# Iterated slot attention with GRU updates and a top-two mixture-of-experts layer

A Trainium2 kernel in raw Bass, and a series of changes to it. Each change is traced through the code, then its result is given.

The kernel processes 32 batches in four passes of eight, and each pass runs three attention iterations over 1500 context tokens followed by an eight-expert feed-forward layer mixed from two experts per slot row. SP issues the loads, stores and transposing DMAs; the PE does matmuls and transposes into PSUM; the scalar engine does activations and copies; the vector engine does reductions, splits and mixing; Pool computes normalisation factors and scales context rows. Float32 operands of the expert matmuls are split into F16 high and low halves and multiplied as three products. A prologue stages 16 weight tiles through the four slots of `stage`, two of them in `early` and two over `hidden`, and the next pass's context is mostly prepared during the expert loop. Each engine runs its own queue, and semaphores, counted per pass with `nth` in the pass loops, order the hand-overs between engines.

## The inputs

The reference program's inputs, by name, type and shape:

~~~text
x: float32 [32, 56, 128]
ctx_1024: float32 [32, 1500, 128]
L0_xattn_Wq: float32 [128, 128]
L0_xattn_Wk: float32 [128, 128]
L0_xattn_Wv: float32 [128, 128]
L0_xattn_gru_wih: float32 [384, 128]
L0_xattn_gru_whh: float32 [384, 128]
L0_xattn_gru_bih: float32 [384]
L0_xattn_gru_bhh: float32 [384]
L0_xattn_slot_norm_w: float32 [128]
L0_xattn_input_norm_w: float32 [128]
L0_ffn_router_w: float32 [8, 128]
L0_ffn_w1: float32 [8, 512, 128]
L0_ffn_w2: float32 [8, 128, 512]
~~~

## The kernel

This version passes the check below. Parts that the changes do not touch are left out, as marked.

~~~python
from contextlib import ExitStack
import numpy as np
import concourse.bass as bass
from concourse import mybir
from concourse.alu_op_type import AluOpType as ALU
ACT = mybir.ActivationFunctionType
F32, F16 = mybir.dt.float32, mybir.dt.float16
AX_X = mybir.AxisListType.X
BATCH, SLOTS, D = 32, 56, 128
TOKENS = 1500
TP = 125
TPE = TP + 1
CHUNKS = TOKENS // TP
HALF = CHUNKS // 2
HI, LO = 0, 1
ITERS = 3
PAIR = 8
NPAIR = BATCH // PAIR
GROUP = 2
NG = PAIR // GROUP
GW = GROUP * SLOTS
PW = PAIR * SLOTS
ROWS = 2 * SLOTS
RT = PW // ROWS
STEPS = ITERS * PAIR
GSTEPS = ITERS * NG
RAW = 3
BANK = 512
TILE_TURNS = 2 * BANK // D
CTILES = 2 * CHUNKS // TILE_TURNS
EXPERTS, HIDDEN = 8, 512
HC = HIDDEN // D
CH = EXPERTS * HC
DOWN_LAG = CTILES
HRING = 4
PADW = PW + D - ROWS
WTILES = EXPERTS
SCALE = float(D) ** -0.5
CTX_UP, QK_UP, ATTN_UP, W_UP = 64.0, 64.0, 2.0 ** 15, 64.0
EPS_RMS, EPS_ATTN, EPS_LN = 1e-6, 1e-6, 1e-5
DMA = 16
XDMA_ROWS = 112
def slot_attention_moe(nc, x, ctx, wq, wk, wv, wih, whh, bih, bhh, slot_w, input_w, router, w1, w2, out):
    with ExitStack() as stack:
        def sb(name, shape, dt=F32):
            return stack.enter_context(nc.sbuf_tensor(name, shape, dt))
        def psum(name, shape):
            return stack.enter_context(nc.psum_tensor(name, shape, F32))
        def sem(name):
            return stack.enter_context(nc.semaphore(name))
# ... lines 51 to 80 left out
        row_rstd = sb("row_rstd", [ROWS, RT])
        ycols = sb("ycols", [128, PW])
        ycols16 = sb("ycols16", [128, 2, PW], F16)
        hidden = sb("hidden", [128, HRING, 2, PADW], F16)
        w1_t = sb("w1_t", [128, 2, EXPERTS, HIDDEN], F16)
        w2_t = sb("w2_t", [128, 2, EXPERTS, HIDDEN], F16)
        router_raw = sb("router_raw", [EXPERTS, D])
        router_t = sb("router_t", [128, EXPERTS])
        early = soft[:, :, :, :].rearrange("p r c k -> p (r c k)")
        spare_stage = hidden[:, :, :, :].rearrange("p r h w -> p (r h w)").bitcast(F32)
        stage = [early[:, s * HC * D:(s + 1) * HC * D].rearrange("p (c d) -> p c d", c=HC) for s in range(2)]
        stage += [spare_stage[:, s * HC * D:(s + 1) * HC * D].rearrange("p (c d) -> p c d", c=HC) for s in range(2)]
        STAGES = len(stage)
        gru_raw = early[:, 2 * HC * D:2 * HC * D + 6 * D].rearrange("p (g d) -> p g d", d=D)
        wih_t = early[:, 2 * HC * D + 6 * D:2 * HC * D + 9 * D]
        wq_sb = sb("wq_sb", [128, D])
        wk_sb = sb("wk_sb", [128, D])
        wv_sb = sb("wv_sb", [128, D])
        wx_t = sb("wx_t", [128, 3 * D])
        wh_t = sb("wh_t", [128, 3 * D])
        wqk = sb("wqk", [128, D])
        vec_raw = sb("vec_raw", [8, D])
# ... lines 103 to 124 left out
        rs_m = sb("rs_m", [ROWS, RT])
        mix = sb("mix", [ROWS, RT, EXPERTS])
        score_ps = psum("score_ps", [128, 4, 512])
        upd_ps = psum("upd_ps", [128, 2, 512])
        gru_ps = psum("gru_ps", [128, 2, 512])
        Q_COLS, QT_COLS, SSQ_COL = slice(0, D), slice(D, D + GW), slice(D + GW, D + GW + 1)
        consts_ready = sem("consts_ready")
        wq_loaded, wk_loaded, wv_loaded = sem("wq_loaded"), sem("wk_loaded"), sem("wv_loaded")
        vec_loaded, gruw_loaded, router_loaded = sem("vec_loaded"), sem("gruw_loaded"), sem("router_loaded")
        stage_loaded = [sem(f"stage_loaded{s}") for s in range(4)]
        ctx_loaded = [sem(f"ctx_loaded{r}") for r in range(RAW)]
        x_loaded, out_stored = sem("x_loaded"), sem("out_stored")
        setup_mm, setup_copied = sem("setup_mm"), sem("setup_copied")
        wtile_turned, wtile_copied = sem("wtile_turned"), sem("wtile_copied")
        squared, ssq_ready, ctx_scaled = sem("squared"), sem("ssq_ready"), sem("ctx_scaled")
        rows_hi_ready, rows_ready, ctx_turned = sem("rows_hi_ready"), sem("rows_ready"), sem("ctx_turned")
        cols_turned = [sem(f"cols_turned{b}") for b in range(PAIR)]
        cols_by_dve, cols_by_act = sem("cols_by_dve"), sem("cols_by_act")
        scores_ready, max_ready, shift_ready = sem("scores_ready"), sem("max_ready"), sem("shift_ready")
# ... lines 144 to 166 left out
        LN_PER = 3
        LNT_PER = 2 * RT
        assert NG == RT and GW == ROWS
        def ln_tile(t):
            return RT + t + 1
        def tile_done_at(n):
            t, rest = divmod(n - LAG - GROUP - 1, GROUP)
            t -= GSTEPS - NG
            return t if 0 <= t < RT and rest == 0 else None
        def nth(i, per, n):
            return i * per + n
        def wait(eng, semaphore, value):
            eng.wait_ge(semaphore, value)
        def wait_reuse(eng, semaphore, i, per, n):
            if n >= 1:
                eng.wait_ge(semaphore, nth(i, per, n))
        class Chain:
            def __init__(self, eng, semaphore):
                self.eng, self.semaphore, self.base, self.count = eng, semaphore, 0, 0
            def enter(self, base):
                self.base, self.count = base, 0
            def link(self, ins):
                self.count += 1
                ins.then_inc(self.semaphore, 1)
                self.eng.wait_ge(self.semaphore, self.base + self.count)
        PRODUCTS = ((HI, HI), (HI, LO), (LO, HI))
        LAST = GSTEPS - 1
        FIRST_TILES = (RT - 1) * ROWS
        def gate_bank(gs):
            return score_ps[:, 0] if gs == LAST else gru_ps[:, 0]
        LAG = 3
        PREP = PAIR + 2
        EARLY = 2
        QUERIES_AT, TURN_Q_AT = 5 * HC + 1, 6 * HC + 3
        def early_at(n):
            b, rest = divmod(n - STEPS, GROUP)
            return b if 0 <= b < EARLY and rest == 0 else None
        ROUNDS = STEPS + LAG + 1
        def gates_at(n):
            gs, rest = divmod(n - LAG - 1, GROUP)
            return gs if 0 <= gs < GSTEPS and rest == 0 else None
        def slots_at(n):
            return gates_at(n - 1)
        def queries_at(n):
            m, rest = divmod(n + 2, GROUP)
            return m if rest == 0 and NG <= m < GSTEPS else None
        def up_home(n):
            return (score_ps if n % 4 < 2 else upd_ps)[:, n % 2, 0:PW]
        def cand_home(gs):
            return upd_ps[:, gs % 2, 2 * GW:3 * GW]
        def z_cand_home(gs):
            return upd_ps[:, gs % 2, 3 * GW:4 * GW]
        def squares(b):
            return ctx_cols[0:TP, b].rearrange("p h c d -> p (h c d)").bitcast(F32)\
                .rearrange("p (c d) -> p c d", c=CHUNKS)
        def cols_tile(b, t):
            flat = ctx_cols[:, b].rearrange("p h c d -> p (h c d)").bitcast(F32)
            return flat[:, t * BANK:(t + 1) * BANK]
        def raw_uses(b):
            return len(range(b % RAW, PAIR, RAW))
        def batch_of(i, b):
            return i * PAIR + b
        block = stack.enter_context(nc.Block())
        @block.sync
        def _(sp):
            def load_ctx(j, b):
                r = b % RAW
                src = ctx[batch_of(j, b):batch_of(j, b) + 1].rearrange("o (p c) d -> p (o c) d", c=CHUNKS)
                if b >= RAW:
                    wait(sp, rows_ready, nth(j, PAIR, b - RAW + 1))
                elif j > 0:
                    wait(sp, rows_ready, nth(j, PAIR, b + RAW * (raw_uses(b) - 1) + 1 - PAIR))
                sp.dma_start(ctx_raw[0:XDMA_ROWS, r], src[0:XDMA_ROWS]).then_inc(ctx_loaded[r], DMA)
                sp.dma_start(ctx_raw[XDMA_ROWS:TP, r], src[XDMA_ROWS:TP]).then_inc(ctx_loaded[r], DMA)
            def turn_ctx(j, b):
                wait(sp, rows_ready, nth(j, PAIR, b + 1))
                sp.dma_start(ctx_cols[:, b].rearrange("p h c d -> p (h c) d"),
                             ctx_rows[:, b].rearrange("p h c d -> p (h c d)"), transpose=True)\
                    .then_inc(cols_turned[b], DMA)
            def rows_of(t, j):
                return t[j * PAIR:(j + 1) * PAIR].rearrange("(t b) k d -> (b k) t d", b=2)
            load_ctx(0, 0)
            sp.dma_start(x_in[:], rows_of(x, 0)).then_inc(x_loaded, DMA)
            sp.dma_start(wq_sb[:], wq).then_inc(wq_loaded, DMA)
            sp.dma_start(wk_sb[:], wk).then_inc(wk_loaded, DMA)
            sp.dma_start(vec_raw[0:3, :], bih.rearrange("(g d) -> g d", d=D)).then_inc(vec_loaded, DMA)
            sp.dma_start(vec_raw[3:6, :], bhh.rearrange("(g d) -> g d", d=D)).then_inc(vec_loaded, DMA)
            sp.dma_start(vec_raw[6:7, :], slot_w.rearrange("(g d) -> g d", d=D)).then_inc(vec_loaded, DMA)
            sp.dma_start(vec_raw[7:8, :], input_w.rearrange("(g d) -> g d", d=D)).then_inc(vec_loaded, DMA)
            sp.dma_start(wv_sb[:], wv).then_inc(wv_loaded, DMA)
            sp.dma_start(gru_raw[:, 0:3, :], wih.rearrange("(g p) d -> p g d", p=128)).then_inc(gruw_loaded, DMA)
            sp.dma_start(gru_raw[:, 3:6, :], whh.rearrange("(g p) d -> p g d", p=128)).then_inc(gruw_loaded, DMA)
            sp.dma_start(router_raw[:], router).then_inc(router_loaded, DMA)
            load_ctx(0, 1)
            load_ctx(0, 2)
            zeros = hidden[0:128 - TP, :, :, :].rearrange("p r h w -> p (r h w)")[:, 0:2 * CHUNKS * D]
            sp.wait_ge(zeros_ready, 1)
            sp.dma_start(ctx_rows[TP:128].rearrange("p b h c d -> p b (h c d)"),
                         zeros.unsqueeze(1).to_broadcast([128 - TP, PAIR, 2 * CHUNKS * D])).then_inc(pads_filled, DMA)
            def load_weights(t):
                if t >= STAGES:
                    sp.wait_ge(wtile_turned, t - STAGES + 1)
                if t < WTILES:
                    src = w1[t].rearrange("(c p) d -> p c d", p=128)
                else:
                    src = w2[t - WTILES].rearrange("d (c p) -> d c p", p=128)
                sp.dma_start(stage[t % STAGES], src).then_inc(stage_loaded[t % STAGES], DMA)
            load_weights(0)
            load_weights(1)
            sp.wait_ge(pads_filled, DMA)
            load_weights(2)
            load_weights(3)
            for k in range(1, PAIR):
                if k + RAW - 1 < PAIR:
                    load_ctx(0, k + RAW - 1)
                if 2 * k + 3 < 2 * WTILES:
                    load_weights(2 * k + 2)
                    load_weights(2 * k + 3)
            def body(i, more):
                if more:
                    for b in range(RAW):
                        load_ctx(i + 1, b)
                    wait(sp, x1_ready, nth(i, RT, RT))
                    sp.dma_start(x_in[:], rows_of(x, i + 1)).then_inc(x_loaded, DMA)
                    for b in range(PAIR):
                        if b + RAW < PAIR:
                            load_ctx(i + 1, b + RAW)
                        turn_ctx(i + 1, b)
                wait(sp, mixed, nth(i, EXPERTS, EXPERTS))
                sp.dma_start(rows_of(out, i), acc[:]).then_inc(out_stored, DMA)
            for i in range(NPAIR):
                body(i, i < NPAIR - 1)
            sp.wait_ge(out_stored, DMA * (NPAIR + 1))
        @block.tensor
        def _(pe):
            def turn_ctx(j, b, t):
                n = CTILES * b + t
                if t == 0:
                    wait(pe, rows_ready, nth(j, PAIR, b + 1))
                if t == 2:
                    wait_reuse(pe, cols_by_dve, j, PAIR, b + 1)
                else:
                    wait_reuse(pe, cols_by_act, j, 2 * PAIR, 2 * (b - 1) + t + 1)
                bank = upd_ps[:, n % 2, :].bitcast(F16)
                for k in range(TILE_TURNS):
                    part, c = divmod(TILE_TURNS * t + k, CHUNKS)
                    mm = pe.transpose(bank[:, k * D:(k + 1) * D], ctx_rows[:, b, part, c, :], ident16[:, :])
                mm.then_inc(ctx_turned, 1)
            def turn_normed(n):
                wait(pe, normed_ready, n)
                for t in range(RT):
                    mm = pe.transpose(gru_ps[:, 1, t * ROWS:(t + 1) * ROWS], normed[:, t, :],
                                      ident[0:ROWS, 0:ROWS])
                mm.then_inc(normed_turned, RT)
            def turn_slots(i, t):
                wait(pe, h_ready, nth(i, GSTEPS, GSTEPS - NG + t + 1))
                wait_reuse(pe, x1_ready, i, RT, t)
                pe.transpose(gru_ps[0:ROWS, 1, t * D:(t + 1) * D], h[:, t, :], ident[:, :]).then_inc(h_turned, 1)
            def turn_ffn_input(i, t):
                if t == 0:
                    wait(pe, shift_ready, nth(i, STEPS, STEPS))
                wait(pe, normed_ready, nth(i, LNT_PER, ln_tile(t)))
                home = score_ps[:, 2, 0:ROWS] if t == RT - 1 else score_ps[:, 3, t * ROWS:(t + 1) * ROWS]
                pe.transpose(home, normed[:, t, :], ident[0:ROWS, 0:ROWS]).then_inc(normed_turned, 1)
            def queries(i, m):
                g = m % NG
# ... lines 333 to 336 left out
            def first_queries(i):
# ... lines 338 to 340 left out
                for m in range(NG):
                    mm = pe.matmul(gru_ps[0:GW, 1, m * D:(m + 1) * D], h[:, m, :], wqk[:, :], start=True, stop=True)
                mm.then_inc(q_mm, NG)
            def turn_first_q(i):
                wait(pe, q_ready, nth(i, GSTEPS, NG))
                for m in range(NG):
                    mm = pe.transpose(gru_ps[:, 0, m * GW:(m + 1) * GW], normed[:, m, :], ident[0:GW, 0:GW])
                mm.then_inc(q_turned, NG)
            def turn_q(i, m):
                wait(pe, q_ready, nth(i, GSTEPS, m + 1))
                pe.transpose(gru_ps[:, 1, QT_COLS], q_rows[:, :], ident[0:GW, 0:GW]).then_inc(q_turned, 1)
            def scores(i, s):
                b, g = s % PAIR, (s // GROUP) % NG
# ... lines 354 to 398 left out
            GATE_COLS = [slice(k * GW, (k + 1) * GW) for k in range(4)]
# ... lines 400 to 409 left out
            def gates_of_updates(i, gs):
# ... lines 411 to 415 left out
                for part in range(3):
                    mm = pe.matmul(gate_bank(gs)[:, GATE_COLS[part]], wx_t[:, part * D:(part + 1) * D], upd[:, :],
                                   start=False, stop=True, skip_group_check=True)
                mm.then_inc(gates_mm, 1)
            def up(i, n):
                e, c = divmod(n, HC)
                wait_reuse(pe, hid_ready, i, CH, n - 3)
                for k, (wp, yp) in enumerate(PRODUCTS):
                    mm = pe.matmul(up_home(n), w1_t[:, wp, e, c * D:(c + 1) * D], ycols16[:, yp, :],
                                   start=(k == 0), stop=(k == 2))
                mm.then_inc(up_ready, 1)
            def down(i, n):
                e, c = divmod(n, HC)
# ... lines 429 to 431 left out
                for t in range(RT):
                    for k, (hp, wp) in enumerate(PRODUCTS):
                        mm = pe.matmul(score_ps[:, 2 + e % 2, t * D:(t + 1) * D],
                                       hidden[:, n % HRING, hp, t * ROWS:t * ROWS + D],
                                       w2_t[:, wp, e, c * D:(c + 1) * D], start=(c == 0 and t == 0 and k == 0),
                                       stop=(c == HC - 1 and k == 2), skip_group_check=True)
                mm.then_inc(down_ready, 1)
            pe.wait_ge(consts_ready, 1)
            pe.wait_ge(vec_loaded, 4 * DMA)
            pe.transpose(gru_ps[:, 0, 0:8], vec_raw[:, :], ident[0:8, 0:8]).then_inc(setup_mm, 1)
            pe.wait_ge(wq_loaded, DMA)
            pe.wait_ge(wk_loaded, DMA)
            pe.matmul(score_ps[:, 0, 0:D], wq_sb[:, :], wk_sb[:, :], start=True, stop=True).then_inc(setup_mm, 1)
            turn_normed(RT)
            pe.wait_ge(gruw_loaded, 2 * DMA)
            for side in range(2):
                for g in range(3):
                    mm = pe.transpose(score_ps[:, 1 + side, g * D:(g + 1) * D], gru_raw[:, 3 * side + g, :], ident[:, :])
                mm.then_inc(setup_mm, 1)
            pe.wait_ge(router_loaded, DMA)
            pe.transpose(score_ps[:, 3, 0:EXPERTS], router_raw[:, :], ident[0:EXPERTS, 0:EXPERTS]).then_inc(setup_mm, 1)
            pe.wait_ge(wv_loaded, DMA)
            pe.wait_ge(setup_copied, 5)
            pe.matmul(score_ps[:, 0, 0:3 * D], wv_sb[:, :], wih_t[:, :], start=True, stop=True).then_inc(setup_mm, 1)
            pe.wait_ge(setup_copied, 6)
            pe.wait_ge(pads_filled, DMA)
            for k in range(1, PREP):
                if 0 <= k - 2 < PAIR:
                    turn_ctx(0, k - 2, 2)
                for t in (2 * k - 2, 2 * k - 1):
                    if t < 2 * WTILES:
                        pe.wait_ge(stage_loaded[t % STAGES], DMA * (t // STAGES + 1))
                        if t >= 4:
                            pe.wait_ge(wtile_copied, t - 3)
                        for c in range(HC):
                            mm = pe.transpose(score_ps[:, t % 4, c * D:(c + 1) * D], stage[t % STAGES][:, c, :], ident[:, :])
                        mm.then_inc(wtile_turned, 1)
                if k - 1 < PAIR:
                    turn_ctx(0, k - 1, 0)
                    turn_ctx(0, k - 1, 1)
                if k == 3:
                    first_queries(0)
                if k == 6:
                    turn_first_q(0)
            pe.wait_ge(wtile_copied, 2 * WTILES)
            scores(0, 0)
            def body(i, more):
# ... lines 479 to 512 left out
                for t in range(RT):
                    if t == 0:
                        wait(pe, cols_ready, nth(i, LN_PER, 2))
                    if t == RT - 1:
                        turn_ffn_input(i, RT - 1)
                        wait(pe, cols_ready, nth(i, LN_PER, 3))
                    mm = pe.matmul(gru_ps[0:ROWS, 0, t * EXPERTS:(t + 1) * EXPERTS],
                                   ycols[:, t * ROWS:(t + 1) * ROWS], router_t[:, :], start=True, stop=True)
                mm.then_inc(logits_ready, 1)
                if i == 0:
                    pe.wait_ge(wtile_copied, 2 * WTILES)
                    pe.wait_ge(zeros_ready, 2)
                wait(pe, y_split, nth(i, 2, 2))
                for n in range(CH + DOWN_LAG):
                    if n < CH:
                        up(i, n)
                    if n >= DOWN_LAG:
                        down(i, n - DOWN_LAG)
                    if more and n == 4 * HC + 2:
                        turn_normed(nth(i + 1, LNT_PER, RT))
                    if more and n == QUERIES_AT:
# ... lines 534 to 541 left out
        EXP_TANH = "exp_and_others"
        @block.scalar
        def _(act):
            def square_ctx(j, b):
                wait(act, ctx_loaded[b % RAW], nth(j, 2 * DMA * raw_uses(b), 2 * DMA * (b // RAW + 1)))
                nc.scalar.activation(squares(b), ctx_raw[0:TP, b % RAW], ACT.Square, scale=1.0 / CTX_UP)\
                    .then_inc(squared, 1)
            def rows_hi(j, b):
                wait(act, ctx_scaled, nth(j, PAIR, b + 1))
                nc.scalar.copy(ctx_rows[0:TP, b, HI], ctx_raw[0:TP, b % RAW]).then_inc(rows_hi_ready, 1)
            def copy_turned(j, b, t):
                wait(act, ctx_turned, nth(j, CTILES * PAIR, CTILES * b + t + 1))
                nc.scalar.copy(cols_tile(b, t), upd_ps[:, (CTILES * b + t) % 2, :]).then_inc(cols_by_act, 1)
            def copy_cols(dst, bank, n):
                wait(act, normed_turned, n)
                nc.scalar.copy(dst, bank[:, 0:PW]).then_inc(cols_ready, 1)
            def square_h(i, m):
                wait(act, h_ready, nth(i, GSTEPS, m - NG + 1))
                wait_reuse(act, q_mm, i, GSTEPS, m)
                nc.scalar.activation(h_sq[:, :], h[:, m % NG, :], ACT.Square).then_inc(h_squared, 1)
            def sum_of_squares(i, m):
                wait(act, q_mm, nth(i, GSTEPS, m + 1))
                nc.scalar.activation(h_ms[:, :], gru_ps[0:GW, 1, SSQ_COL], ACT.Identity, bias=h_eps[:, :], scale=1.0)\
                    .then_inc(h_ms_ready, 1)
# ... lines 566 to 573 left out
            def first_square_h(i):
                nc.scalar.activation(ycols[:, :], hflat, ACT.Square).then_inc(h_squared, NG)
# ... lines 576 to 617 left out
            def gate_tanh(i, gs):
                wait(act, gates_mm, nth(i, GSTEPS, gs + 1))
                wait_reuse(act, z_ready, i, GSTEPS, gs)
                for part in range(2):
                    nc.scalar.activation(gates[:, part * GW:(part + 1) * GW],
                                         gate_bank(gs)[:, part * GW:(part + 1) * GW], ACT.Tanh,
                                         bias=half_rz[:, part:part + 1], scale=0.5).then_inc(gates_tanh, 1)
            def gate_of_state(i, gs):
                wait(act, gates_tanh, nth(i, 2 * GSTEPS, 2 * gs + 2))
                wait_reuse(act, h_ready, i, GSTEPS, gs - 1)
                nc.scalar.activation(z_gate[:, gs % 2, :], gates[:, GW:2 * GW], ACT.Identity, bias=half_col[:, :],
                                     scale=0.5).then_inc(z_ready, 1)
            def candidate(i, gs):
                wait(act, npre_ready, nth(i, GSTEPS, gs + 1))
                nc.scalar.activation(cand_home(gs), npre[:, :], ACT.Tanh, bias=vec[:, 2:3]).then_inc(cand_ready, 1)
# ... lines 633 to 648 left out
            def body(i, more):
# ... lines 650 to 678 left out
                attn_hi(i, STEPS - 1)
                if more:
                    square_ctx(i + 1, 1)
                gate_tanh(i, LAST - 1)
                gate_of_state(i, LAST - 1)
                candidate(i, LAST - 1)
                gate_tanh(i, LAST)
                gate_of_state(i, LAST)
                candidate(i, LAST)
                for n, (cols, bank) in enumerate(((slice(0, FIRST_TILES), score_ps[:, 3, 0:FIRST_TILES]),
                                                  (slice(FIRST_TILES, PW), score_ps[:, 2, 0:ROWS]))):
                    wait(act, normed_turned, nth(i, LNT_PER, ln_tile(RT - 2 + n)))
                    nc.scalar.copy(ycols[:, cols], bank).then_inc(cols_ready, 1)
                    nc.scalar.copy(ycols16[:, HI, cols], bank).then_inc(y_hi_ready, 1)
                wait(act, router_shift, nth(i, 1, 1))
                nc.scalar.activation(rs_e[:], rs_z[:], ACT.Exp).then_inc(router_exp, 1)
                act.preload_act_table(ACT.Gelu)
                def hid_hi(n):
                    wait(act, gelu_ready, nth(i, CH, n + 1))
                    wait_reuse(act, down_ready, i, CH, n - HRING + 1)
                    nc.scalar.copy(hidden[:, n % HRING, HI, 0:PW], up_home(n)).then_inc(hid_hi_ready, 1)
                for n in range(CH):
                    wait(act, up_ready, nth(i, CH, n + 1))
                    nc.scalar.activation(up_home(n), up_home(n), ACT.Gelu, scale=1.0 / W_UP).then_inc(gelu_ready, 1)
                    if n >= 1:
                        hid_hi(n - 1)
                    e, c = divmod(n, HC)
                    if more:
                        if c == 3 and EARLY <= e + 2 < PAIR:
                            square_ctx(i + 1, e + 2)
                        if n == 2:
                            rows_hi(i + 1, 0)
                        if e >= 1 and c == 0:
                            rows_hi(i + 1, e)
                        if n == 4 * HC + 3:
                            copy_cols(hflat, gru_ps[:, 1], nth(i + 1, LNT_PER, RT))
                        if n == QUERIES_AT - 1:
                            wait(act, cols_ready, nth(i + 1, LN_PER, 1))
                            first_square_h(i + 1)
                        if n == QUERIES_AT + 1:
                            first_sum_of_squares(i + 1)
                        if n == TURN_Q_AT - 1:
                            scale_first_q(i + 1)
# ... lines 722 to 729 left out
        def _(pool):
            chain = Chain(pool, pool_order)
            CTX_LINKS, LN_LINKS = 2, 1
            PRO = 4 + CTX_LINKS * PAIR + LN_LINKS
            PER = CTX_LINKS * PAIR + LN_LINKS + LN_LINKS * RT
            def root_ctx(j, b):
                r = b % 2
                wait(pool, ssq_ready, nth(j, PAIR, b + 1))
                chain.link(nc.gpsimd.tensor_tensor(ctx_ms[0:TP, r], ssq[0:TP, r], ssq_eps[0:TP, :], ALU.add))
                chain.link(nc.gpsimd.tensor_tensor(ctx_rstd[0:TP, r], ctx_ms[0:TP, r], mhalf[0:TP, :], ALU.pow))
            def multiply_ctx(b):
                rows = ctx_raw[0:TP, b % RAW]
                nc.gpsimd.tensor_tensor(rows, rows, ctx_rstd[0:TP, b % 2].unsqueeze(2).to_broadcast([TP, CHUNKS, D]),
                                        ALU.mult).then_inc(ctx_scaled, 1)
            def scale_ctx(j, b):
                root_ctx(j, b)
                multiply_ctx(b)
            def rstd_rows(n):
                wait(pool, var_ready, n)
                chain.link(nc.gpsimd.tensor_tensor(row_var[:, :], mv[:, :, 1], var_eps[:, :], ALU.add))
                nc.gpsimd.tensor_tensor(row_rstd[:, :], row_var[:, :], mhalf[0:ROWS, 0:RT], ALU.pow)\
                    .then_inc(rstd_ready, RT)
            def rstd_tile(i, t):
                wait(pool, var_ready, nth(i, LNT_PER, ln_tile(t)))
                chain.link(nc.gpsimd.tensor_tensor(row_var[:, t:t + 1], mv[:, t, 1:2], var_eps[:, 0:1], ALU.add))
                nc.gpsimd.tensor_tensor(row_rstd[:, t:t + 1], row_var[:, t:t + 1], mhalf[0:ROWS, 0:1], ALU.pow)\
                    .then_inc(rstd_ready, 1)
            def rstd_h(i, m):
                wait(pool, h_ms_ready, nth(i, GSTEPS, m + 1))
                nc.gpsimd.tensor_tensor(h_rstd[:, :], h_ms[:, :], mhalf[0:GW, 0:1], ALU.pow).then_inc(h_rstd_ready, 1)
            def first_rstd_h(i):
                wait(pool, h_ms_ready, nth(i, GSTEPS, NG))
                nc.gpsimd.tensor_tensor(first_rstd[:, :], first_ms[:, :], mhalf[0:GW, 0:NG], ALU.pow)\
                    .then_inc(h_rstd_ready, NG)
# ... lines 764 to 772 left out
            chain.link(nc.gpsimd.memset(mhalf[:, :], -0.5))
            chain.link(nc.gpsimd.tensor_copy(ident16[:, :], ident[:, :]))
            nc.gpsimd.tensor_copy(ones16[:, :], ones[:, :]).then_inc(consts_ready, 1)
            nc.gpsimd.memset(hidden[:, :, :, :].rearrange("p r h w -> p (r h w)"), 0.0).then_inc(zeros_ready, 1)
            rstd_rows(RT)
            for b in range(PAIR):
                scale_ctx(0, b)
                if b == 4:
                    first_rstd_h(0)
            pool.wait_ge(wtile_turned, 2 * WTILES)
            nc.gpsimd.memset(hidden[:, :, :, PW:PADW], 0.0).then_inc(zeros_ready, 1)
            def keep_slots(i, gs):
                wait(pool, z_ready, nth(i, GSTEPS, gs + 1))
                nc.gpsimd.tensor_tensor(zh[:, gs % 2, :], z_gate[:, gs % 2, :], h[:, gs % NG, :], ALU.mult)\
                    .then_inc(zh_ready, 1)
            def attn_lo(i, s):
                wait(pool, attn_hi_ready, nth(i, STEPS, s + 1))
                nc.gpsimd.tensor_tensor(attn[0:TP, s % 3, LO], soft[0:TP, s % 4], attn[0:TP, s % 3, HI],
                                        ALU.subtract).then_inc(attn_ready, 1)
            def body(i, more):
                chain.enter(PRO + i * PER)
                for n in range(STEPS - 1):
                    if queries_at(n) is not None:
                        rstd_h(i, queries_at(n))
                    if slots_at(n) is not None:
                        keep_slots(i, slots_at(n))
                    if n >= 2:
                        attn_lo(i, n - 2)
                    if n >= 1:
                        s = n - 1
                        wait(pool, rden_ready, nth(i, STEPS, s + 1))
                        a = soft[0:TP, s % 4]
                        nc.gpsimd.tensor_tensor(a, a, rden[0:TP, s % 2].unsqueeze(2).to_broadcast([TP, CHUNKS, SLOTS]),
                                                ALU.mult).then_inc(soft_ready, 1)
                keep_slots(i, LAST - 2)
                attn_lo(i, STEPS - 3)
                attn_lo(i, STEPS - 2)
                attn_lo(i, STEPS - 1)
                rstd_tile(i, 0)
                if more:
                    root_ctx(i + 1, 0)
                keep_slots(i, LAST - 1)
                keep_slots(i, LAST)
                for t in range(1, RT):
                    rstd_tile(i, t)
                if more:
                    wait(pool, normed_ready, nth(i, LNT_PER, ln_tile(RT - 1)))
                    multiply_ctx(0)
                if more:
                    for e in range(1, EXPERTS):
                        scale_ctx(i + 1, e)
                        if e == EXPERTS - 2:
                            first_rstd_h(i + 1)
                        if e == 2:
                            rstd_rows(nth(i + 1, LNT_PER, RT))
            for i in range(NPAIR):
                body(i, i < NPAIR - 1)
        @block.vector
        def _(dve):
            chain = Chain(dve, dve_order)
            LN_LINKS, ROUTER_LINKS = 1, 17
            PRO = 2 + LN_LINKS
            PER = LN_LINKS + LN_LINKS * RT + ROUTER_LINKS
            def sum_squares(j, b):
                wait(dve, squared, nth(j, PAIR, b + 1))
                wait_reuse(dve, ctx_scaled, j, PAIR, b - 1)
                nc.vector.tensor_reduce(ssq[0:TP, b % 2], squares(b), AX_X, ALU.add).then_inc(ssq_ready, 1)
            def rows_lo(j, b):
                wait(dve, rows_hi_ready, nth(j, PAIR, b + 1))
                nc.vector.tensor_tensor(ctx_rows[0:TP, b, LO], ctx_raw[0:TP, b % RAW], ctx_rows[0:TP, b, HI],
                                        ALU.subtract).then_inc(rows_ready, 1)
            def copy_turned(j, b):
                wait(dve, ctx_turned, nth(j, CTILES * PAIR, CTILES * b + 1))
                nc.vector.tensor_copy(cols_tile(b, 0), upd_ps[:, (CTILES * b) % 2, :]).then_inc(cols_by_dve, 1)
            def row_stats(src):
                for t in range(RT):
                    ins = nc.vector.bn_stats(stats[:, t, :], src[:, t, :])
                chain.link(ins)
                nc.vector.memset(spare[:, :], 0.0)
                for t in range(RT):
                    ins = nc.vector.bn_aggr(mv[:, t, :], stats[:, t, :])
                ins.then_inc(var_ready, RT)
            def normalize(src, n):
                wait(dve, rstd_ready, n)
                for t in range(RT):
                    ins = nc.vector.tensor_scalar(normed[:, t, :], src[:, t, :], mv[:, t, 0:1], row_rstd[:, t:t + 1],
                                                  ALU.subtract, ALU.mult)
                ins.then_inc(normed_ready, RT)
            def add_slots(i, t):
                wait(dve, h_turned, nth(i, RT, t + 1))
# ... lines 863 to 870 left out
            def norm_tile(i, t):
                wait(dve, rstd_ready, nth(i, LNT_PER, ln_tile(t)))
                nc.vector.tensor_scalar(normed[:, t, :], acc[:, t, :], mv[:, t, 0:1], row_rstd[:, t:t + 1],
                                        ALU.subtract, ALU.mult).then_inc(normed_ready, 1)
# ... lines 875 to 879 left out
            def first_qk_lo(i):
                wait(dve, qk_hi_ready, nth(i, GSTEPS, NG))
                nc.vector.scalar_tensor_tensor(out=qk[:, :, LO, :],
                                               in0=gru_ps[:, 0, 0:PW].rearrange("p (g w) -> p g w", g=NG),
                                               scalar=key_scale[:, :], in1=qk[:, :, HI, :],
                                               op0=ALU.mult, op1=ALU.subtract).then_inc(qk_ready, NG)
# ... lines 886 to 930 left out
            def wide(a):
                return a.unsqueeze(2).to_broadcast([ROWS, RT, EXPERTS])
            def router_probs(i):
                logits = gru_ps[0:ROWS, 0, 0:RT * EXPERTS].rearrange("p (t e) -> p t e", e=EXPERTS)
                wait(dve, logits_ready, nth(i, 1, 1))
                chain.link(nc.vector.tensor_reduce(rs_m[:], logits, AX_X, ALU.max))
                nc.vector.tensor_tensor(rs_z[:], logits, wide(rs_m[:]), ALU.subtract).then_inc(router_shift, 1)
                wait(dve, router_exp, nth(i, 1, 1))
                chain.link(nc.vector.tensor_reduce(rs_m[:], rs_e[:], AX_X, ALU.add))
                chain.link(nc.vector.reciprocal(rs_m[:], rs_m[:]))
                chain.link(nc.vector.tensor_tensor(rs_p[:], rs_e[:], wide(rs_m[:]), ALU.mult))
            def largest(src, dst):
                chain.link(nc.vector.tensor_reduce(rs_m[:], src[:], AX_X, ALU.max))
                chain.link(nc.vector.tensor_tensor(rs_k[:], src[:], wide(rs_m[:]), ALU.is_equal))
                chain.link(nc.vector.tensor_tensor(rs_k[:], rs_k[:], rank[:], ALU.mult))
                chain.link(nc.vector.tensor_reduce(rs_m[:], rs_k[:], AX_X, ALU.max))
                chain.link(nc.vector.tensor_tensor(dst[:], rs_k[:], wide(rs_m[:]), ALU.is_equal))
            def second_largest():
                chain.link(nc.vector.scalar_tensor_tensor(out=rs_q[:], in0=rs_1[:], scalar=-2.0, in1=rs_p[:],
                                                          op0=ALU.mult, op1=ALU.add))
                largest(rs_q, rs_z)
            def mix_weights():
                chain.link(nc.vector.tensor_tensor(mix[:], rs_1[:], rs_z[:], ALU.add))
                chain.link(nc.vector.scalar_tensor_tensor(out=mix[:], in0=mix[:], scalar=1.0 / W_UP, in1=rs_p[:],
                                                          op0=ALU.mult, op1=ALU.mult))
            def banks(n):
                return score_ps[0:TP, 2 * (n % 2):2 * (n % 2) + 2, 0:HALF * SLOTS].rearrange("p h (c k) -> p h c k", k=SLOTS)
            def den_home(s, k):
                o = HALF * SLOTS + k * CHUNKS
                return score_ps[0:TP, 2 * ((s + 1) % 2) + 1, o:o + CHUNKS]
            def maxima(i, n):
                wait(dve, scores_ready, nth(i, STEPS, n + 1))
                nc.vector.tensor_reduce(top[0:TP, n % 2], banks(n), AX_X, ALU.max).then_inc(max_ready, 1)
# ... lines 964 to 969 left out
            def slot_sums(i, s):
                wait(dve, exp_ready, nth(i, STEPS, s + 1))
                nc.vector.tensor_reduce(den_home(s, 0), soft[0:TP, s % 4], AX_X, ALU.add).then_inc(den_ready, 1)
# ... lines 973 to 1016 left out
            def body(i, more):
# ... lines 1018 to 1065 left out
                for t in range(1, RT):
                    norm_tile(i, t)
                for n, (cols, bank) in enumerate(((slice(0, FIRST_TILES), score_ps[:, 3, 0:FIRST_TILES]),
                                                  (slice(FIRST_TILES, PW), score_ps[:, 2, 0:ROWS]))):
                    wait(dve, y_hi_ready, nth(i, 2, n + 1))
                    wait(dve, cols_ready, nth(i, LN_PER, n + 2))
                    nc.vector.tensor_tensor(ycols16[:, LO, cols], bank, ycols16[:, HI, cols], ALU.subtract)\
                        .then_inc(y_split, 1)
                router_probs(i)
                if more:
                    sum_squares(i + 1, 1)
                for n in range(CH + HC):
                    e, c = divmod(n, HC)
                    if 1 <= n <= CH:
                        k = n - 1
                        wait(dve, hid_hi_ready, nth(i, CH, k + 1))
                        nc.vector.tensor_tensor(hidden[:, k % HRING, LO, 0:PW], up_home(k),
                                                hidden[:, k % HRING, HI, 0:PW], ALU.subtract).then_inc(hid_ready, 1)
                    if n == 1:
                        largest(rs_p, rs_1)
                    if n == 2:
                        second_largest()
                    if n == 3:
                        mix_weights()
                    if e >= 1 and c == 2:
                        wait(dve, down_ready, nth(i, CH, HC * e))
                        if e >= 2:
                            wait(dve, mixed, nth(i, EXPERTS, e - 1))
                        for t in range(RT):
                            ins = nc.vector.scalar_tensor_tensor(
                                out=acc[:, t, :], in0=score_ps[0:ROWS, 2 + (e - 1) % 2, t * D:(t + 1) * D],
                                scalar=mix[:, t, e - 1:e], in1=acc[:, t, :], op0=ALU.mult, op1=ALU.add)
                        ins.then_inc(mixed, 1)
                    if more:
                        if EARLY <= e + 1 < PAIR and c == 0:
                            sum_squares(i + 1, e + 1)
                        if n == 3:
                            rows_lo(i + 1, 0)
                        if 1 <= e < PAIR and c == 1:
                            rows_lo(i + 1, e)
                        if n == HC + 3:
                            wait(dve, x_loaded, nth(i + 1, DMA, DMA))
                            row_stats(x_in)
                        if n == 3 * HC + 3:
                            normalize(x_in, nth(i + 1, LNT_PER, RT))
                        if n == TURN_Q_AT + 4:
                            first_qk_lo(i + 1)
            for i in range(NPAIR):
                body(i, i < NPAIR - 1)
_INS = ['x', 'ctx_1024', 'L0_xattn_Wq', 'L0_xattn_Wk', 'L0_xattn_Wv', 'L0_xattn_gru_wih', 'L0_xattn_gru_whh',
        'L0_xattn_gru_bih', 'L0_xattn_gru_bhh', 'L0_xattn_slot_norm_w', 'L0_xattn_input_norm_w',
        'L0_ffn_router_w', 'L0_ffn_w1', 'L0_ffn_w2']
_OUT = ((32, 56, 128), 'float32')
def kernel(**inputs):
# ... lines 1120 to 1125 left out
    for name in _INS:
        a = _np.ascontiguousarray(inputs[name])
        arrays[f"in_{name}_dram"] = a
        args.append(nc.dram_tensor(f"in_{name}_dram", a.shape, _mybir.dt.from_np(a.dtype), kind="ExternalInput").ap())
    dt = _mybir.dt.from_np(_np.dtype(_OUT[1]))
    args.append(nc.dram_tensor("out_0_dram", _OUT[0], dt, kind="ExternalOutput").ap())
# ... lines 1132 to 1135 left out
~~~

## The check

Each version is built for the chip and then run in the instruction-level simulator with its race detector on. The run must end, and the outputs must be finite and agree with the reference within bounds. A version can fail by a data race (a PSUM bank conflict among them), a semaphore race, a deadlock, NaN or inf, wrong values, a read of memory that it has not written, or a refusal by the build. The simulator fills memory that was never written with NaN and refuses most reads of bytes that still belong to an earlier tile.

## Change 1, to the kernel above

~~~diff
--- before.py
+++ after.py
@@ -87,10 +87,7 @@
         router_raw = sb("router_raw", [EXPERTS, D])
         router_t = sb("router_t", [128, EXPERTS])
         early = soft[:, :, :, :].rearrange("p r c k -> p (r c k)")
-        spare_stage = hidden[:, :, :, :].rearrange("p r h w -> p (r h w)").bitcast(F32)
-        stage = [early[:, s * HC * D:(s + 1) * HC * D].rearrange("p (c d) -> p c d", c=HC) for s in range(2)]
-        stage += [spare_stage[:, s * HC * D:(s + 1) * HC * D].rearrange("p (c d) -> p c d", c=HC) for s in range(2)]
-        STAGES = len(stage)
+        stage = early[:, 0:2 * HC * D].rearrange("p (s c d) -> p s c d", s=2, c=HC)
         gru_raw = early[:, 2 * HC * D:2 * HC * D + 6 * D].rearrange("p (g d) -> p g d", d=D)
         wih_t = early[:, 2 * HC * D + 6 * D:2 * HC * D + 9 * D]
         wq_sb = sb("wq_sb", [128, D])
@@ -131,7 +128,7 @@
         consts_ready = sem("consts_ready")
         wq_loaded, wk_loaded, wv_loaded = sem("wq_loaded"), sem("wk_loaded"), sem("wv_loaded")
         vec_loaded, gruw_loaded, router_loaded = sem("vec_loaded"), sem("gruw_loaded"), sem("router_loaded")
-        stage_loaded = [sem(f"stage_loaded{s}") for s in range(4)]
+        stage_loaded = [sem("stage_loaded0"), sem("stage_loaded1")]
         ctx_loaded = [sem(f"ctx_loaded{r}") for r in range(RAW)]
         x_loaded, out_stored = sem("x_loaded"), sem("out_stored")
         setup_mm, setup_copied = sem("setup_mm"), sem("setup_copied")
@@ -264,24 +261,20 @@
             sp.dma_start(ctx_rows[TP:128].rearrange("p b h c d -> p b (h c d)"),
                          zeros.unsqueeze(1).to_broadcast([128 - TP, PAIR, 2 * CHUNKS * D])).then_inc(pads_filled, DMA)
             def load_weights(t):
-                if t >= STAGES:
-                    sp.wait_ge(wtile_turned, t - STAGES + 1)
+                if t >= 2:
+                    sp.wait_ge(wtile_turned, t - 1)
                 if t < WTILES:
                     src = w1[t].rearrange("(c p) d -> p c d", p=128)
                 else:
                     src = w2[t - WTILES].rearrange("d (c p) -> d c p", p=128)
-                sp.dma_start(stage[t % STAGES], src).then_inc(stage_loaded[t % STAGES], DMA)
+                sp.dma_start(stage[:, t % 2], src).then_inc(stage_loaded[t % 2], DMA)
             load_weights(0)
             load_weights(1)
-            sp.wait_ge(pads_filled, DMA)
-            load_weights(2)
-            load_weights(3)
             for k in range(1, PAIR):
                 if k + RAW - 1 < PAIR:
                     load_ctx(0, k + RAW - 1)
-                if 2 * k + 3 < 2 * WTILES:
-                    load_weights(2 * k + 2)
-                    load_weights(2 * k + 3)
+                load_weights(2 * k)
+                load_weights(2 * k + 1)
             def body(i, more):
                 if more:
                     for b in range(RAW):
@@ -294,6 +287,7 @@
                         turn_ctx(i + 1, b)
                 wait(sp, mixed, nth(i, EXPERTS, EXPERTS))
                 sp.dma_start(rows_of(out, i), acc[:]).then_inc(out_stored, DMA)
+            sp.wait_ge(pads_filled, DMA)
             for i in range(NPAIR):
                 body(i, i < NPAIR - 1)
             sp.wait_ge(out_stored, DMA * (NPAIR + 1))
@@ -460,11 +454,11 @@
                     turn_ctx(0, k - 2, 2)
                 for t in (2 * k - 2, 2 * k - 1):
                     if t < 2 * WTILES:
-                        pe.wait_ge(stage_loaded[t % STAGES], DMA * (t // STAGES + 1))
+                        pe.wait_ge(stage_loaded[t % 2], DMA * (t // 2 + 1))
                         if t >= 4:
                             pe.wait_ge(wtile_copied, t - 3)
                         for c in range(HC):
-                            mm = pe.transpose(score_ps[:, t % 4, c * D:(c + 1) * D], stage[t % STAGES][:, c, :], ident[:, :])
+                            mm = pe.transpose(score_ps[:, t % 4, c * D:(c + 1) * D], stage[:, t % 2, c, :], ident[:, :])
                         mm.then_inc(wtile_turned, 1)
                 if k - 1 < PAIR:
                     turn_ctx(0, k - 1, 0)
@@ -521,7 +515,6 @@
                 mm.then_inc(logits_ready, 1)
                 if i == 0:
                     pe.wait_ge(wtile_copied, 2 * WTILES)
-                    pe.wait_ge(zeros_ready, 2)
                 wait(pe, y_split, nth(i, 2, 2))
                 for n in range(CH + DOWN_LAG):
                     if n < CH:
@@ -779,8 +772,6 @@
                 scale_ctx(0, b)
                 if b == 4:
                     first_rstd_h(0)
-            pool.wait_ge(wtile_turned, 2 * WTILES)
-            nc.gpsimd.memset(hidden[:, :, :, PW:PADW], 0.0).then_inc(zeros_ready, 1)
             def keep_slots(i, gs):
                 wait(pool, z_ready, nth(i, GSTEPS, gs + 1))
                 nc.gpsimd.tensor_tensor(zh[:, gs % 2, :], z_gate[:, gs % 2, :], h[:, gs % NG, :], ALU.mult)\
@@ -816,7 +807,6 @@
                 for t in range(1, RT):
                     rstd_tile(i, t)
                 if more:
-                    wait(pool, normed_ready, nth(i, LNT_PER, ln_tile(RT - 1)))
                     multiply_ctx(0)
                 if more:
                     for e in range(1, EXPERTS):
@@ -1099,9 +1089,7 @@
                     if more:
                         if EARLY <= e + 1 < PAIR and c == 0:
                             sum_squares(i + 1, e + 1)
-                        if n == 3:
-                            rows_lo(i + 1, 0)
-                        if 1 <= e < PAIR and c == 1:
+                        if e < PAIR and c == 3:
                             rows_lo(i + 1, e)
                         if n == HC + 3:
                             wait(dve, x_loaded, nth(i + 1, DMA, DMA))
~~~

The change returns weight staging to two slots in `early`, drops the second `hidden` memset and its wait, and moves or removes waits around `pads_filled`, `multiply_ctx(0)` and `rows_lo`. Two things are to be checked: whether the columns `PW:PADW` of `hidden` are written and ordered before `down` reads them, and whether `multiply_ctx(0)` stays ordered after every read of unscaled `ctx_raw` without `normed_ready`.

`down` at `t = 3` reads columns 336 to 463 of a `hidden` half, so 448 to 463 are `PW:PADW`. The Pool memset zeroes all of `hidden`; `hid_hi` and the vector subtraction then write `0:PW`, and `stage` lies in `early`. SP waits for `zeros_ready` 1 before the DMA that raises `pads_filled`, and the PE waits for `pads_filled` 16 before its prologue loop. The zeros are therefore ordered before every `down`. SP's own `pads_filled` wait still precedes the bodies, whose `turn_ctx` reads the pad rows. From tile 2 on, tile t's load waits for `wtile_turned` t - 1, so tile t - 2 has been turned out of the slot, and `DMA * (t // 2 + 1)` counts that slot's loads through tile t.

`square_ctx` reads the unscaled rows and raises `squared`. For batch 0 `sum_squares` awaits 8(i+1)+1 there before raising `ssq_ready`, and `root_ctx(i + 1, 0)` awaits that count on Pool ahead of `multiply_ctx(0)`. `rows_hi` reads only after `ctx_scaled`. The in-place scaling follows the unscaled read without `normed_ready`.

`rows_lo(i + 1, e)` now runs at vector step 4e+3, which has awaited `hid_hi(4e + 2)`. The scalar engine issues that behind `rows_hi` of batch e, at step 2 or 4e, so the moved wait is met.

Verdict: it passes the check.

Result: the version passed the check.

## Change 2, to the kernel above

~~~diff
--- before.py
+++ after.py
@@ -685,6 +685,8 @@
                 gate_tanh(i, LAST)
                 gate_of_state(i, LAST)
                 candidate(i, LAST)
+                if more:
+                    square_ctx(i + 1, 2)
                 for n, (cols, bank) in enumerate(((slice(0, FIRST_TILES), score_ps[:, 3, 0:FIRST_TILES]),
                                                   (slice(FIRST_TILES, PW), score_ps[:, 2, 0:ROWS]))):
                     wait(act, normed_turned, nth(i, LNT_PER, ln_tile(RT - 2 + n)))
@@ -1072,8 +1074,9 @@
                     nc.vector.tensor_tensor(ycols16[:, LO, cols], bank, ycols16[:, HI, cols], ALU.subtract)\
                         .then_inc(y_split, 1)
                 router_probs(i)
-                if more:
-                    sum_squares(i + 1, 1)
+                largest(rs_p, rs_1)
+                second_largest()
+                mix_weights()
                 for n in range(CH + HC):
                     e, c = divmod(n, HC)
                     if 1 <= n <= CH:
@@ -1081,13 +1084,7 @@
                         wait(dve, hid_hi_ready, nth(i, CH, k + 1))
                         nc.vector.tensor_tensor(hidden[:, k % HRING, LO, 0:PW], up_home(k),
                                                 hidden[:, k % HRING, HI, 0:PW], ALU.subtract).then_inc(hid_ready, 1)
-                    if n == 1:
-                        largest(rs_p, rs_1)
-                    if n == 2:
-                        second_largest()
-                    if n == 3:
-                        mix_weights()
-                    if e >= 1 and c == 2:
+                    if e >= 1 and c == 3:
                         wait(dve, down_ready, nth(i, CH, HC * e))
                         if e >= 2:
                             wait(dve, mixed, nth(i, EXPERTS, e - 1))
@@ -1097,16 +1094,22 @@
                                 scalar=mix[:, t, e - 1:e], in1=acc[:, t, :], op0=ALU.mult, op1=ALU.add)
                         ins.then_inc(mixed, 1)
                     if more:
-                        if EARLY <= e + 1 < PAIR and c == 0:
-                            sum_squares(i + 1, e + 1)
+                        if n == 1:
+                            sum_squares(i + 1, 1)
+                        if n == 2:
+                            rows_lo(i + 1, 0)
                         if n == 3:
-                            rows_lo(i + 1, 0)
-                        if 1 <= e < PAIR and c == 1:
+                            sum_squares(i + 1, 2)
+                        if n == HC + 1:
+                            rows_lo(i + 1, 1)
+                        if 2 <= e < PAIR and c == 0:
                             rows_lo(i + 1, e)
-                        if n == HC + 3:
+                        if 1 <= e < PAIR - 2 and c == 2:
+                            sum_squares(i + 1, e + 2)
+                        if n == HC + 1:
                             wait(dve, x_loaded, nth(i + 1, DMA, DMA))
                             row_stats(x_in)
-                        if n == 3 * HC + 3:
+                        if n == 3 * HC + 1:
                             normalize(x_in, nth(i + 1, LNT_PER, RT))
                         if n == TURN_Q_AT + 4:
                             first_qk_lo(i + 1)
~~~

The change adds `square_ctx(i + 1, 2)` before the scalar engine's column copies and reorders the vector engine's routing, mixing, `sum_squares`, `rows_lo`, `row_stats` and `normalize` steps. Two things are to be checked: whether `squared` rises once per batch, in the order `sum_squares` counts, and whether each vector wait at its new place can be met without later vector work.

The new `square_ctx(i + 1, 2)` stands ahead of the column copies, and the scalar loop keeps `if c == 3 and EARLY <= e + 2 < PAIR:`, which at n = 3 calls `square_ctx(i + 1, 2)` again. Both calls write `squares(2)`, held in `ctx_cols`, and both raise `squared`. For i = 0, `sum_squares(1, 2)` waits for `squared` at `nth(1, 8, 3)` = 11, which the earlier call reaches.

At vector step 3 the latest scalar instruction awaited is `hid_hi(2)`, and the scalar engine issues the second Square directly behind it. The vector read of `ctx_cols` and that write have no order. From then on `squared` stands one high: `sum_squares(1, 3)` at n = 6 passes at 12, while `square_ctx(1, 3)` is issued at scalar step 7. That stale read is later in the vector queue, so the repeated write is met first.

The moved vector waits can be met. `rows_lo` of batch 0 at n = 2, of batch 1 at n = 5 and of each later batch e at n = 4e needs `rows_hi` from the same scalar step, or for batch 1 from the step before, and Pool's scaling, whose `sum_squares` the vector engine has already issued.

Verdict: it fails with a data race.

Result: the version failed with a data race.

~~~text
RaceCondition: Single-core race (core 0)
READ(ctx_cols) without proper synchronization with prior op WRITE(ctx_cols) which is Activation instruction #213, but this READ is only synchronized with Activation instructions through #212.
Prior Instruction I-13666 : ACT Activation wait:S[ctx_loaded2]>=96 out=[dt.float32@ctx_cols_set+3072:[[12288, 125], [1, 1536]]] in=[dt.float32@ctx_raw_set+3072:[[4608, 125], [1, 1536]], 0, 0.015625, 0] func=ActivationFunctionType.Square  update:S[squared]++1
Current Instruction I-16924 : DVE TensorReduce wait:S[ctx_scaled]>=9 out=[dt.float32@ssq_set:[[24, 125], [1, 12]]] in=[dt.float32@ctx_cols_set+3072:[[12288, 125], [128, 12], [1, 128]]] op=AluOpType.add axis=AxisListType.X  update:S[ssq_ready]++1
~~~

## Change 3, on top of change 1

~~~diff
--- before.py
+++ after.py
@@ -678,6 +678,8 @@
                 gate_tanh(i, LAST)
                 gate_of_state(i, LAST)
                 candidate(i, LAST)
+                if more:
+                    square_ctx(i + 1, 2)
                 for n, (cols, bank) in enumerate(((slice(0, FIRST_TILES), score_ps[:, 3, 0:FIRST_TILES]),
                                                   (slice(FIRST_TILES, PW), score_ps[:, 2, 0:ROWS]))):
                     wait(act, normed_turned, nth(i, LNT_PER, ln_tile(RT - 2 + n)))
@@ -697,12 +699,14 @@
                         hid_hi(n - 1)
                     e, c = divmod(n, HC)
                     if more:
-                        if c == 3 and EARLY <= e + 2 < PAIR:
+                        if n == 1:
+                            rows_hi(i + 1, 0)
+                        if n == HC:
+                            rows_hi(i + 1, 1)
+                        if e >= 1 and c == 1 and e + 2 < PAIR:
                             square_ctx(i + 1, e + 2)
-                        if n == 2:
-                            rows_hi(i + 1, 0)
-                        if e >= 1 and c == 0:
-                            rows_hi(i + 1, e)
+                        if e >= 1 and c == 3 and e + 1 < PAIR:
+                            rows_hi(i + 1, e + 1)
                         if n == 4 * HC + 3:
                             copy_cols(hflat, gru_ps[:, 1], nth(i + 1, LNT_PER, RT))
                         if n == QUERIES_AT - 1:
@@ -807,6 +811,7 @@
                 for t in range(1, RT):
                     rstd_tile(i, t)
                 if more:
+                    wait(pool, normed_ready, nth(i, LNT_PER, ln_tile(RT - 1)))
                     multiply_ctx(0)
                 if more:
                     for e in range(1, EXPERTS):
@@ -1062,8 +1067,9 @@
                     nc.vector.tensor_tensor(ycols16[:, LO, cols], bank, ycols16[:, HI, cols], ALU.subtract)\
                         .then_inc(y_split, 1)
                 router_probs(i)
-                if more:
-                    sum_squares(i + 1, 1)
+                largest(rs_p, rs_1)
+                second_largest()
+                mix_weights()
                 for n in range(CH + HC):
                     e, c = divmod(n, HC)
                     if 1 <= n <= CH:
@@ -1071,13 +1077,7 @@
                         wait(dve, hid_hi_ready, nth(i, CH, k + 1))
                         nc.vector.tensor_tensor(hidden[:, k % HRING, LO, 0:PW], up_home(k),
                                                 hidden[:, k % HRING, HI, 0:PW], ALU.subtract).then_inc(hid_ready, 1)
-                    if n == 1:
-                        largest(rs_p, rs_1)
-                    if n == 2:
-                        second_largest()
-                    if n == 3:
-                        mix_weights()
-                    if e >= 1 and c == 2:
+                    if e >= 1 and c == 3:
                         wait(dve, down_ready, nth(i, CH, HC * e))
                         if e >= 2:
                             wait(dve, mixed, nth(i, EXPERTS, e - 1))
@@ -1087,14 +1087,22 @@
                                 scalar=mix[:, t, e - 1:e], in1=acc[:, t, :], op0=ALU.mult, op1=ALU.add)
                         ins.then_inc(mixed, 1)
                     if more:
-                        if EARLY <= e + 1 < PAIR and c == 0:
-                            sum_squares(i + 1, e + 1)
-                        if e < PAIR and c == 3:
+                        if n == 1:
+                            sum_squares(i + 1, 1)
+                        if n == 2:
+                            rows_lo(i + 1, 0)
+                        if n == 3:
+                            sum_squares(i + 1, 2)
+                        if n == HC + 1:
+                            rows_lo(i + 1, 1)
+                        if 2 <= e < PAIR and c == 0:
                             rows_lo(i + 1, e)
-                        if n == HC + 3:
+                        if 1 <= e < PAIR - 2 and c == 2:
+                            sum_squares(i + 1, e + 2)
+                        if n == HC + 1:
                             wait(dve, x_loaded, nth(i + 1, DMA, DMA))
                             row_stats(x_in)
-                        if n == 3 * HC + 3:
+                        if n == 3 * HC + 1:
                             normalize(x_in, nth(i + 1, LNT_PER, RT))
                         if n == TURN_Q_AT + 4:
                             first_qk_lo(i + 1)
~~~

The change reschedules `square_ctx` and `rows_hi` on the scalar engine and the routing, `sum_squares` and `rows_lo` steps on the vector engine, and restores the `normed_ready` wait before `multiply_ctx(0)`. Two things are to be checked: whether `square_ctx` and `rows_hi` each run once per batch, in batch order, and whether the waits among the scalar, vector, Pool and sync queues form no cycle.

`square_ctx(i + 1, 1)` and `square_ctx(i + 1, 2)` stand ahead of the scalar loop; `e >= 1 and c == 1 and e + 2 < PAIR` then selects n = 5, 9, 13, 17, 21 for batches 3 to 7. `rows_hi` takes batches 0 and 1 at n = 1 and 4, and batches 2 to 7 at n = 7, 11, 15, 19, 23, 27. Each comes once and ascending, so the counts match the batches.

Vector step n first awaits `hid_hi(n - 1)`, issued in scalar step n. `sum_squares` of batches 3 to 7 stands one step behind its Square, and every `rows_lo` one step behind its `rows_hi`, so those waits concern passed scalar steps.

`rows_hi` of batch b >= 3, at 4b-1, needs `scale_ctx` fed by vector step 4b-6. Its Square at 4b-7 needs `load_ctx`, released by `rows_lo(i + 1, b - 3)` at vector step 2, 5 or 4b-12. Pool's `rstd_rows` needs vector step 5, and `first_rstd_h` needs scalar step 22, before `rows_hi` at 27. The `normed_ready` wait needs `norm_tile(i, 3)`, ahead of the vector loop. Every dependence points backwards, so no cycle forms.

Verdict: it passes the check.

Result: the version passed the check.
